# A change to a kernel

A Trainium2 kernel in Tile for eight cores. Each change is traced through the code before it is run; then its result is given, and at the end why.

## The inputs

From the reference program:

~~~python
kernel_name = 'mk_xattn_ffn_d2_seqx_r4_316195'
~~~

The reference program's inputs, by name, type and shape, before any split over the cores:

~~~text
x: bfloat16 [16, 112, 256]
ctx_1024: bfloat16 [16, 375, 256]
L0_xattn_Wq: bfloat16 [256, 256]
L0_xattn_bq: bfloat16 [256]
L0_xattn_Wk: bfloat16 [256, 256]
L0_xattn_bk: bfloat16 [256]
L0_xattn_Wv: bfloat16 [256, 256]
L0_xattn_bv: bfloat16 [256]
L0_xattn_Wo: bfloat16 [256, 256]
L0_xattn_bo: bfloat16 [256]
L0_ffn_classifier_weight: bfloat16 [40, 256]
L0_ffn_e_score_correction_bias: bfloat16 [40]
L0_ffn_gate_up_proj: bfloat16 [40, 256, 256]
L0_ffn_down_proj: bfloat16 [32, 256, 128]
L1_xattn_Wq: bfloat16 [256, 256]
L1_xattn_bq: bfloat16 [256]
L1_xattn_Wk: bfloat16 [256, 256]
L1_xattn_bk: bfloat16 [256]
L1_xattn_Wv: bfloat16 [256, 256]
L1_xattn_bv: bfloat16 [256]
L1_xattn_Wp: bfloat16 [256, 256]
L1_xattn_bp: bfloat16 [256]
L1_ffn_w_gate: bfloat16 [704, 256]
L1_ffn_w_up: bfloat16 [704, 256]
L1_ffn_w_down: bfloat16 [256, 704]
~~~

## The kernel

This version passes the check below.

~~~python
from concourse import bass, mybir
AF = mybir.ActivationFunctionType
OP = mybir.AluOpType
AX = mybir.AxisListType
BF = mybir.dt.bfloat16
F16 = mybir.dt.float16
F32 = mybir.dt.float32
F32R = mybir.dt.float32r
I32 = mybir.dt.int32
NT = 112
H = 256
NC = 384
NE = 32
FF = 704
MAGIC = 4194304.0
TIE = 1.0 + 2.0 ** -21
SHIFT = (3.0, 16.0)
SAFE = ((0.03, 6e4), (1e-25, 1e30))
def input_shard_spec():
    s = ("core_a", "core_b", "hbm")
    return {"x": (s, None, None), "ctx_1024": (s, None, None),
            "L1_ffn_w_gate": (s, None), "L1_ffn_w_up": (s, None), "L1_ffn_w_down": (s, None)}
def kernel(tc, ins, outs):
    nc = tc.nc
    V, S, G, T = nc.vector, nc.scalar, nc.gpsimd, nc.tensor
    out = outs[0]
    with (
        tc.sbuf_pool(name="cst", bufs=1) as cst,
        tc.sbuf_pool(name="wk", bufs=2) as wk,
        tc.sbuf_pool(name="wk3", bufs=2) as wk3,
        tc.tile_pool(name="ps_s", bufs=2, space=bass.MemoryType.PSUM) as ps_s,
        tc.tile_pool(name="ps_o", bufs=1, space=bass.MemoryType.PSUM) as ps_o,
        tc.tile_pool(name="ps_g", bufs=3, space=bass.MemoryType.PSUM) as ps_g,
        tc.tile_pool(name="ps_w", bufs=1, space=bass.MemoryType.PSUM) as ps_w,
        tc.tile_pool(name="ps_a", bufs=1, space=bass.MemoryType.PSUM) as ps_a,
    ):
        def ps(pool, dt=F32):
            n = 512 if dt in (F32, F32R) else 1024
            return pool.tile([128, n], dt, tag="t", name="ps")
        onesf = cst.tile([128, 128], F32, name="onesf")
        G.memset(onesf[:], 1.0)
        identf = cst.tile([128, 128], F32, name="identf")
        G.affine_select(out=identf[:], in_=onesf[:], compare_op=OP.is_equal, fill=0.0, base=0,
                        pattern=[[-1, 128]], channel_multiplier=1)
        ident = cst.tile([128, 128], F16, name="ident")
        V.tensor_copy(out=ident[:], in_=identf[:])
        identb = cst.tile([128, 128], BF, name="identb")
        V.tensor_copy(out=identb[:], in_=identf[:])
        oneb = cst.tile([128, 1], BF, name="oneb")
        V.memset(oneb[:], 1.0)
        mhalf = cst.tile([128, 1], F32, name="mhalf")
        V.memset(mhalf[:], -0.5)
        ma = cst.tile([128, 1], F32, name="ma")
        mb = cst.tile([128, 1], F32, name="mb")
        cmask = cst.tile([128, 1], F32, name="cmask")
        G.affine_select(out=ma[:], in_=onesf[:, 0:1], compare_op=OP.is_ge, fill=0.0, base=111,
                        pattern=[[0, 1]], channel_multiplier=-1)
        G.affine_select(out=mb[:], in_=onesf[:, 0:1], compare_op=OP.is_ge, fill=0.0, base=-121,
                        pattern=[[0, 1]], channel_multiplier=1)
        V.tensor_tensor(out=cmask[:], in0=ma[:], in1=mb[:], op=OP.add)
        pidx = cst.tile([128, 1], I32, name="pidx")
        G.iota(pidx[:], pattern=[[0, 1]], base=0, channel_multiplier=1)
        pand = cst.tile([128, 1], I32, name="pand")
        V.tensor_single_scalar(out=pand[:], in_=pidx[:], scalar=16, op=OP.bitwise_and)
        pf = cst.tile([128, 1], F32, name="pf")
        V.tensor_copy(out=pf[:], in_=pand[:])
        qmask = cst.tile([128, 2, 2], F32, name="qmask")
        for L, sc in ((0, 0.25), (1, -0.25)):
            last_const = V.tensor_scalar(out=qmask[:, L, 1:2], in0=pf[:], scalar1=sc / 16.0, scalar2=None, op0=OP.mult)
            V.tensor_scalar(out=qmask[:, L, 0:1], in0=pf[:], scalar1=-sc / 16.0, scalar2=sc, op0=OP.mult, op1=OP.add)
        selc = cst.tile([128, 32], F32, name="selc")
        G.tensor_tensor(out=selc[:], in0=identf[:, 0:32], in1=identf[:, 32:64], op=OP.add)
        sel = cst.tile([128, 32], F16, name="sel")
        G.tensor_copy(out=sel[:], in_=selc[:])
        x_in = []
        for b in range(2):
            t = cst.tile([NT, H], BF, name=f"xin{b}")
            nc.scalar.dma_start(out=t[:], in_=ins["x"][b])
            x_in.append(t)
        ctxT = cst.tile([128, 2, 2, NC], BF, name="ctxT")
        def ld_ctx(b):
            c = ins["ctx_1024"][b]
            nc.sync.dma_start_transpose(out=ctxT[:, :, b, 0:368], in_=c[0:368, :])
            nc.sync.dma_start_transpose(out=ctxT[:, :, b, 368:384], in_=c[359:375, :])
        wqT, wkT, woT = {}, {}, {}
        wvT = cst.tile([128, 2, 512], BF, name="wvT")
        def ld_w(dst, name):
            nc.sync.dma_start_transpose(out=dst, in_=ins[name][:, :])
        for L in range(2):
            wqT[L] = cst.tile([128, 2, H], BF, name=f"wqT{L}")
            wkT[L] = cst.tile([128, 2, H], BF, name=f"wkT{L}")
            woT[L] = cst.tile([128, 2, H], BF, name=f"woT{L}")
        p0, p1 = "L0_xattn_", "L1_xattn_"
        wnat = {}
        every = [cst.tile([128, 8, H], BF, name=f"every{b}") for b in range(2)]
        for i, n in enumerate((p0 + "Wk", p0 + "Wq", p0 + "Wv", p1 + "Wv", p0 + "Wo")):
            t = every[i // 4][:, 2 * (i % 4):2 * (i % 4) + 2, :]
            q = nc.scalar if n in (p0 + "Wk", p0 + "Wq") else nc.sync
            q.dma_start(out=t, in_=ins[n].rearrange("(a p) h -> p a h", p=128))
            wnat[n] = t
            if n == p0 + "Wq":
                ld_ctx(0)
        ld_ctx(1)
        wcn = cst.tile([40, H], BF, name="wcn")
        nc.sync.dma_start(out=wcn[:], in_=ins["L0_ffn_classifier_weight"][:, :])
        wcT = cst.tile([128, 2, 40], BF, name="wcT")
        fw_n = cst.tile([88, 2, H], BF, name="fw_n")
        fw_d = cst.tile([128, 176], BF, name="fw_d")
        def ld_ffn():
            nc.sync.dma_start(out=fw_n[:, 0, :], in_=ins["L1_ffn_w_gate"][:, :])
            nc.sync.dma_start(out=fw_n[:, 1, :], in_=ins["L1_ffn_w_up"][:, :])
            for q in range(4):
                nc.sync.dma_start(out=fw_d[q * 32:(q + 1) * 32, :], in_=ins["L1_ffn_w_down"][:, q * 176:(q + 1) * 176])
        ld_ffn()
        bcol = cst.tile([128, 4, 2], BF, name="bcol")
        bqc = cst.tile([128, 4, 2], F32, name="bqc")
        bob = cst.tile([NT, 2, H], BF, name="bob")
        bof = [cst.tile([NT, H], F32, name=f"bof{L}") for L in range(2)]
        ebias = cst.tile([NT, 40], BF, name="ebias")
        def ld_bias():
            for i, n in enumerate((p0 + "bq", p0 + "bv", p1 + "bq", p1 + "bv")):
                G.dma_start(out=bcol[:, i, :], in_=ins[n].rearrange("(m p) -> p m", p=128))
            for i, n in enumerate((p0 + "bo", p1 + "bp")):
                G.dma_start(out=bob[:, i, :],
                                    in_=ins[n].rearrange("(o h) -> o h", o=1).broadcast_to([NT, H]))
            G.dma_start(
                out=ebias[:],
                in_=ins["L0_ffn_e_score_correction_bias"].rearrange("(o h) -> o h", o=1).broadcast_to([NT, 40]),
            )
            V.tensor_copy(out=bqc[:], in_=bcol[:])
        def bias_loads():
            yield 0, 0.1
            ld_bias()
            yield 0, 0
        def out_bias(L, pool):
            p = ps(pool)
            for m in range(2):
                T.matmul(p[:NT, :H], bcol[:, 2 * L + 1, m:m + 1].broadcast_to([128, NT]), woT[L][:, m, :],
                         start=m == 0, stop=m == 1)
            V.tensor_tensor(out=bof[L][:], in0=p[:NT, :H], in1=bob[:, L, :], op=OP.add)
        gu = ins["L0_ffn_gate_up_proj"].rearrange("e i h -> (e i) h")
        dn = ins["L0_ffn_down_proj"].rearrange("e h i -> (e h) i")
        wgu, wdn = [], []
        for g in range(8):
            t = cst.tile([128, 2, 1024], BF, name=f"wgu{g}")
            nc.sync.dma_start_transpose(out=t[:], in_=gu[g * 1024:(g + 1) * 1024, :])
            wgu.append(t)
            t = cst.tile([128, 1, 1024], BF, name=f"wdn{g}")
            nc.sync.dma_start_transpose(out=t[:], in_=dn[g * 1024:(g + 1) * 1024, :])
            wdn.append(t)
            if g == 1:
                ld_w(wkT[1][:], p1 + "Wk")
                ld_w(wqT[1][:], p1 + "Wq")
                ld_w(woT[1][:], p1 + "Wp")
        kT = {}
        vt = {}
        e_t = {}
        for L in range(2):
            for b in range(2):
                kT[L, b] = cst.tile([128, 2, NC], F32R if L == 0 else F16, name=f"kT{L}{b}")
        for b in range(2):
            v = cst.tile([128, 3, 32, 17], F16, name=f"v{b}")
            V.memset(v[:, 0:2, :, 16:17], 1.0)
            V.tensor_copy(out=v[:, 2, :, 16], in_=cmask[:].broadcast_to([128, 32]))
            vt[b] = v
        for b in range(2):
            t = cst.tile([128, 2, 12 * 224 + 16], BF, name=f"e{b}")
            G.memset(t[:, :, 12 * 224:], 0.0)
            e_t[b] = t
        whl = [cst.tile([NT, 128], F16, name=f"whl{b}") for b in range(2)]
        for b in range(2):
            V.memset(whl[b][:, 64:128], 0.0)
        def layernorm(x, sx, hl):
            st = wk.tile([NT, 6], F32, name="st" + sx, bufs=1)
            mv = wk.tile([NT, 2], F32, name="mv" + sx, bufs=1)
            rs = wk.tile([NT, 2], F32, name="rs" + sx, bufs=1)
            V.bn_stats(out=st[:], in_=x[:])
            V.bn_aggr(out=mv[:], in_=st[:])
            V.tensor_scalar(out=rs[:, 0:1], in0=mv[:, 1:2], scalar1=1e-5, scalar2=None, op0=OP.add)
            G.tensor_tensor(out=rs[:, 1:2], in0=rs[:, 0:1], in1=mhalf[:NT, :], op=OP.pow)
            xn = wk.tile([NT, H], F32, name="xn" + sx, bufs=1)
            xh = wk.tile([NT, 2, H], F16, name="xh" + sx, bufs=1)
            def norm(o):
                V.tensor_scalar(out=o, in0=x[:], scalar1=mv[:, 0:1], scalar2=rs[:, 1:2],
                                op0=OP.subtract, op1=OP.mult)
            if hl:
                norm(xh[:, 0, :])
            norm(xn[:])
            if hl:
                V.tensor_tensor(out=xh[:, 1, :], in0=xn[:], in1=xh[:, 0, :], op=OP.subtract)
            return xn, xh
        def transposed(src, pool, dt=F16, nb=4, dst=None):
            p = ps(pool, dt)
            for i in range(nb):
                T.transpose(p[:, i * NT:(i + 1) * NT], src[:, i * 128:(i + 1) * 128],
                            (ident if dt == F16 else identb)[:NT, :NT])
            V.tensor_copy(out=dst[:, 0:nb * NT], in_=p[:, 0:nb * NT])
        class Interleaver:
            def __init__(self):
                self.t, self.done, self.streams = 0.0, {}, []
                self.warm_pool = None
            def add(self, prio, gen):
                self.streams.append([prio, len(self.streams), gen, 0.0, None])
            def run(self):
                while self.streams:
                    self.streams.sort(key=lambda x: x[:2])
                    soonest, pick = None, None
                    for st in self.streams:
                        ready = st[3]
                        if st[4] is not None:
                            if st[4] not in self.done:
                                continue
                            ready = max(ready, self.done[st[4]])
                        if ready <= self.t:
                            pick = st
                            break
                        if soonest is None or ready < soonest:
                            soonest = ready
                    if pick is None:
                        assert soonest is not None
                        keep_warm(self.warm_pool, soonest - self.t, 2.2 if self.t else 1.45)
                        self.t = soonest
                        continue
                    pick[4] = None
                    try:
                        r = next(pick[2])
                    except StopIteration:
                        self.streams.remove(pick)
                        continue
                    if r[0] == "need":
                        pick[4] = r[1]
                        continue
                    self.t += r[0]
                    pick[3] = self.t + r[1]
                    for key, d in r[2] if len(r) > 2 else ():
                        self.done[key] = self.t + d
        zeros = cst.tile([128, 512], BF, name="zeros")
        V.memset(zeros[:], 0.0)
        def keep_warm(pool, gap, rate):
            n = int((gap - 0.1) * rate)
            if pool is None or n < 1:
                return
            p = ps(pool)
            for _ in range(n):
                T.matmul(p[:], zeros[:, 0:128], zeros[:], start=True, stop=True)
        def pe_w(name, dst, eng, pool):
            p = ps(pool, BF)
            pv = p[:, 0:512].rearrange("p (k r) -> p k r", k=2)
            for k in range(2):
                for a in range(2):
                    T.transpose(pv[:, k, a * 128:(a + 1) * 128], wnat[name][:, a, k * 128:(k + 1) * 128], identb[:])
            eng(out=dst, in_=pv)
        def kv_tile(L, b, m, pool, eng):
            p = ps(pool)
            for k in range(2):
                T.matmul(p[:, :NC], wkT[L][:, k, m * 128:(m + 1) * 128], ctxT[:, k, b, :],
                         start=k == 0, stop=k == 1)
            eng(out=kT[L, b][:, m, :], in_=p[:, :NC])
        def v_tile(b, blk, pool, on_act):
            p = ps(pool)
            for k in range(2):
                T.matmul(p[:], ctxT[:, k, b, blk * 128:(blk + 1) * 128], wvT[:, k, :],
                         start=k == 0, stop=k == 1)
            src, dst = p[:].rearrange("p (h d) -> p h d", d=16), vt[b][:, blk, :, 0:16]
            if blk == 2 and on_act:
                S.activation(out=dst, in_=src, func=AF.Copy, scale=cmask[:])
            elif blk == 2:
                V.tensor_scalar(out=dst, in0=src, scalar1=cmask[:], scalar2=None, op0=OP.mult)
            elif on_act:
                S.copy(out=dst, in_=src)
            else:
                V.tensor_copy(out=dst, in_=src)
        def setup0():
            yield 0, 4.9
            pe_w(p0 + "Wk", wkT[0][:], S.copy, ps_s)
            yield 0.45, 0.0
            pe_w(p0 + "Wq", wqT[0][:], V.tensor_copy, ps_s)
            yield 0.45, 0.5, [("wq", 0.7)]
            for m in range(2):
                kv_tile(0, 0, m, ps_s, S.copy)
                yield 0.5, 0.2, [(("k", 0, 0), 0.9)]
            pe_w(p0 + "Wv", wvT[:, :, 0:256], V.tensor_copy, ps_w)
            pe_w(p1 + "Wv", wvT[:, :, 256:512], S.copy, ps_s)
            yield 0.9, 1.0
            for blk in range(3):
                v_tile(0, blk, ps_s, False)
                yield 0.6, 0.2, [(("v", 0), 0.9)]
            yield "need", ("qk", 0, 0)
            pe_w(p0 + "Wo", woT[0][:], V.tensor_copy, ps_w)
            yield 0.4, 0.6
            out_bias(0, ps_w)
            yield 0.3, 0.0, [("wo", 0.8)]
        def setup1():
            yield "need", ("qk", 0, 0)
            p = ps(ps_w, BF)
            for k in range(2):
                T.transpose(p[:, k * 40:(k + 1) * 40], wcn[:, k * 128:(k + 1) * 128], identb[:40, :40])
            V.tensor_copy(out=wcT[:].rearrange("p k e -> p (k e)"), in_=p[:, 0:80])
            yield 0.1, 0.1, [("wc", 0.3)]
            for m in range(2):
                kv_tile(0, 1, m, ps_g, S.copy)
                yield 0.4, 0.3, [(("k", 0, 1), 0.9)]
            for blk in range(3):
                v_tile(1, blk, ps_g, True)
                yield 0.5, 0.4, [(("v", 1), 0.8)]
        def setup2():
            yield "need", "wo"
            yield "need", ("v", 1)
            yield 0, 0.5
            for b in range(2):
                for m in range(2):
                    kv_tile(1, b, m, ps_g, S.copy)
                    yield 0.65, 0.3, [(("k", 1, b), 0.7)]
            out_bias(1, ps_w)
            yield 0.3, 1.0
            yield from ffn_weights()
        rzall = cst.tile([NT, 2, 2, 16], F32, name="rzall")
        def safe_scores(L, b, qp, e, pool):
            dt, idt = (F16, ident) if L == 0 else (BF, identb)
            for m in range(2):
                for h in range(8):
                    j, par = h // 2, h % 2
                    p = ps(pool)
                    T.matmul(p[:NT, :NC], qp[32 * j:32 * j + 32, m, par, :], kT[L, b][32 * j:32 * j + 32, m, :],
                             start=True, stop=True, tile_position=(32 * j, 0))
                    nm = wk.tile([NT, 1], F32, name="nm")
                    V.tensor_reduce(out=nm[:], in_=p[:NT, :NC], axis=AX.X, op=OP.max, negate=True)
                    et = wk.tile([NT, NC], dt, name="et")
                    S.activation(out=et[:], in_=p[:NT, :NC], func=AF.Exp, bias=nm[:])
                    pt = ps(pool, dt)
                    for k in range(3):
                        T.transpose(pt[:, k * NT:(k + 1) * NT], et[:, k * 128:(k + 1) * 128], idt[:NT, :NT])
                    ev = e[:, m, j * 672:(j + 1) * 672].rearrange("p (k c) -> p k c", c=224)
                    V.tensor_copy(out=ev[:, :, par * NT:(par + 1) * NT],
                                  in_=pt[:, 0:3 * NT].rearrange("p (k c) -> p k c", c=NT))
        count = cst.tile([1, 1], I32, name="count")
        def guard():
            yield "need", ("av", 1, 1)
            yield 0, 2.5
            ok = wk.tile([NT, 2, 32], F32, name="ok", bufs=1)
            okc = wk.tile([NT, 1], F32, name="okc", bufs=1)
            okb = wk.tile([NT, 1], BF, name="okb", bufs=1)
            for L, (lo, hi) in enumerate(SAFE):
                r = rzall[:, L].rearrange("p b h -> p (b h)")
                V.tensor_scalar(out=ok[:, L], in0=r, scalar1=1.0 / hi, scalar2=None, op0=OP.is_ge)
                V.scalar_tensor_tensor(out=ok[:, L], in0=r, scalar=1.0 / lo, in1=ok[:, L], op0=OP.is_le, op1=OP.mult)
            V.tensor_reduce(out=okc[:], in_=ok[:].rearrange("p a h -> p (a h)"), axis=AX.X, op=OP.add)
            V.tensor_copy(out=okb[:], in_=okc[:])
            yield 0, 3.0
            p = ps(ps_w)
            T.matmul(p[0:1, 0:1], okb[:], oneb[:NT, :], start=True, stop=True)
            V.tensor_copy(out=count[:], in_=p[0:1, 0:1])
            yield 0.1, 0.0
        def attention(L, b, x, x_new, pool, pool_o, pools=None, safe=False):
            if L == 1:
                yield "need", ("x2", b)
            slack = {(0, 1): 1.3, (1, 0): 1.15}.get((L, b), 1.0)
            xn, xh = layernorm(x, f"a{b}", True) if L or safe else ln0[b]
            yield 0, (3.4 + 3.8 * (L == 0)) * slack
            yield "need", "wq"
            xT = wk.tile([128, 4 * NT], F16, name="xT")
            transposed(xh[:].rearrange("p a h -> p (a h)"), pool, dst=xT)
            yield 0.25, 0.7 * slack
            qp = wk.tile([128, 2, 2, NT], F32R if L == 0 else F16, name=f"qp{L}")
            pq = ps(pool)
            for m in range(2):
                o = pq[:, m * NT:(m + 1) * NT]
                for i in range(4):
                    T.matmul(o, wqT[L][:, i % 2, m * 128:(m + 1) * 128], xT[:, i * NT:(i + 1) * NT],
                             start=i == 0, stop=i == 3)
            for m in range(2):
                qi = V.scalar_tensor_tensor(
                    out=qp[:, m], in0=pq[:, m * NT:(m + 1) * NT].unsqueeze(1).broadcast_to([128, 2, NT]),
                    scalar=bqc[:, 2 * L, m:m + 1], in1=qmask[:, L, :].unsqueeze(2).broadcast_to([128, 2, NT]),
                    op0=OP.add, op1=OP.mult)
            q_done[L, b] = qi
            yield 0.45 + 0.3 * (L == 0), 1.1 * slack, [(("q", L, b), 1.0)]
            yield "need", ("k", L, b)
            e = e_t[b][:].bitcast(F16) if L == 0 else e_t[b][:]
            ev = [e[:, m, 0:12 * 224].rearrange("p (j k c) -> p j k c", j=4, k=3) for m in range(2)]
            po = ps(pool_o)
            if pool_o is ps_a:
                il.warm_pool = None
            def av(jp):
                for m in range(2):
                    for h in range(4 * jp, 4 * jp + 4):
                        j, par = h // 2, h % 2
                        hd = m * 8 + h
                        for k in range(3):
                            off = (j * 3 + k) * 224 + par * NT
                            T.matmul(po[:, hd * 17:(hd + 1) * 17], e[:, m, off:off + 128],
                                     vt[b][:, k, L * 16 + hd, :], start=k == 0, stop=k == 2)
            if safe:
                safe_scores(L, b, qp, e, pool)
                av(0)
                av(1)
            wide = pools is not None or pool is ps_g
            for jp in (() if safe else (1, 0)):
                js = (2 * jp, 2 * jp + 1)
                for ci, combo in enumerate((((0, 0), (0, 1)), ((1, 0), (1, 1)), ((0, 2), (1, 2)))):
                    sp = {j: ps(pools[(ci + jp) % 2] if pools else pool) for j in js}
                    for i, (m, k) in enumerate(combo):
                        for j in js:
                            T.matmul(sp[j][:, i * 224:(i + 1) * 224],
                                     kT[L, b][32 * j:32 * j + 32, m, k * 128:(k + 1) * 128],
                                     qp[32 * j:32 * j + 32, m].rearrange("p a c -> p (a c)"),
                                     start=True, stop=True, tile_position=(32 * j, 0))
                    for j in js:
                        m0, k0 = combo[0]
                        if m0 == combo[1][0]:
                            dst = ev[m0][:, j, 0:2, :]
                        else:
                            c0 = (j * 3 + 2) * 224
                            dst = e[:, :, c0:c0 + 224]
                        S.activation(out=dst, in_=sp[j][:, 0:448].rearrange("p (k c) -> p k c", c=224),
                                     func=AF.Exp, bias=-SHIFT[L])
                    yield 0.25 + 0.15 * (L == 0), (0.8 if wide else 1.2) * slack
                    if jp == 0 and ci == 1:
                        yield "need", ("v", b)
                        av(1)
                        yield 0.75, 0.0
            if not safe:
                yield 0, 1.0 * slack, [(("qk", L, b), 0.0)]
                av(0)
            pov = po[:NT, 0:272].rearrange("p (h d) -> p h d", d=17)
            rz = rzall[:, L, b, :]
            V.reciprocal(out=rz, in_=pov[:, :, 16])
            on = wk.tile([NT, H], F32, name="on")
            oh = wk.tile([NT, 2, H], F16, name="oh")
            V.tensor_tensor(out=on[:].rearrange("p (h d) -> p h d", d=16), in0=pov[:, :, 0:16],
                            in1=rz.unsqueeze(2).broadcast_to([NT, 16, 16]), op=OP.mult)
            S.copy(out=oh[:, 0, :], in_=on[:])
            V.tensor_tensor(out=oh[:, 1, :], in0=on[:], in1=oh[:, 0, :], op=OP.subtract)
            yield 0.7, 2.6 * slack, [(("av", L, b), 0.0)]
            yield "need", "wo"
            xb = wk.tile([NT, H], F32, name="xb")
            G.tensor_tensor(out=xb[:], in0=x[:], in1=bof[L][:], op=OP.add)
            oT = wk.tile([128, 4 * NT], F16, name="oT")
            transposed(oh[:].rearrange("p a h -> p (a h)"), pool, dst=oT)
            yield 0.25, 0.7 * slack
            pw = ps(pool)
            for i in range(4):
                T.matmul(pw[:NT, :H], oT[:, i * NT:(i + 1) * NT], woT[L][:, i % 2, :], start=i == 0, stop=i == 3)
            V.tensor_tensor(out=x_new[:], in0=pw[:NT, :H], in1=xb[:], op=OP.add)
            yield 0.45 + 0.4 * (L == 0), 0.0, [(("x1" if L == 0 else "x3", b), 0.7)]
        anchors, vanchors = [], []
        gate, mx, q_done = {}, {}, {}
        def gating(b, x):
            yield "need", ("x1", b)
            slack = 1.0 if b == 0 else 1.5
            xn, xh = layernorm(x, "m", True)
            yield 0, 3.6 * slack
            yield "need", "wc"
            xT = wk.tile([128, 4 * NT], F16, name="mxT")
            transposed(xh[:].rearrange("p a h -> p (a h)"), ps_s, dst=xT)
            mx[b] = xT
            yield 0.25, 0.6, [(("mxT", b), 0.6)]
            pl = ps(ps_s)
            for i in range(4):
                T.matmul(pl[:NT, :40], xT[:, i * NT:(i + 1) * NT], wcT[:, i % 2, :], start=i == 0, stop=i == 3)
            lg = pl[:NT, 0:40]
            sm = wk.tile([NT, 8], F32, name="sm")
            V.tensor_reduce(out=sm[:, 0:1], in_=lg, axis=AX.X, op=OP.max, negate=True)
            ex = wk.tile([NT, 40], F32, name="ex")
            S.activation(out=ex[:], in_=lg, func=AF.Exp, bias=sm[:, 0:1], accum_out=sm[:, 1:2])
            V.reciprocal(out=sm[:, 2:3], in_=sm[:, 1:2])
            bs = wk.tile([NT, 40], F32, name="bs")
            V.scalar_tensor_tensor(out=bs[:], in0=ex[:], scalar=sm[:, 2:3], in1=ebias[:], op0=OP.mult, op1=OP.add)
            m8 = wk.tile([NT, 8], F32, name="m8")
            V.max(out=m8[:], in_=bs[:])
            V.memset(m8[:, 6:8], -3e38)
            mr = wk.tile([NT, 40], F32, name="mr")
            V.match_replace(out=mr[:], in_to_replace=m8[:], in_values=bs[:], imm_value=-1e30)
            V.tensor_scalar(out=ex[:], in0=ex[:], scalar1=sm[:, 2:3], scalar2=1.25, op0=OP.mult, op1=OP.mult)
            w = wk.tile([NT, 40], F32, name="w")
            V.scalar_tensor_tensor(out=w[:], in0=mr[:], scalar=-1e29, in1=ex[:], op0=OP.is_le, op1=OP.mult)
            V.tensor_copy(out=whl[b][:, 0:32], in_=w[:, 0:32])
            V.tensor_tensor(out=whl[b][:, 32:64], in0=w[:, 0:32], in1=whl[b][:, 0:32], op=OP.subtract)
            V.tensor_reduce(out=sm[:, 3:4], in_=w[:, 32:40], axis=AX.X, op=OP.add)
            V.tensor_scalar(out=sm[:, 3:4], in0=sm[:, 3:4], scalar1=2.0, scalar2=None, op0=OP.mult)
            yield 0.15, 3.5 * slack
            pt = ps(ps_s, F16)
            T.transpose(pt[:, :NT], whl[b][:], ident[:NT, :NT])
            wT = wk.tile([128, NT], F16, name="wT")
            V.tensor_copy(out=wT[:], in_=pt[:, :NT])
            base = wk.tile([NT, H], F32, name="base")
            V.scalar_tensor_tensor(out=base[:], in0=xn[:], scalar=sm[:, 3:4], in1=x[:], op0=OP.mult, op1=OP.add)
            gate[b] = (xT, wT, base)
            yield 0.06, 0.0, [(("wT", b), 0.3)]
        def moe(x_new):
            acc = {}
            n = 4 * NT
            gu, act = {}, {}
            def weight(i):
                b, g = divmod(i, 8)
                pw = ps(ps_w)
                for e in range(4):
                    c = g * 4 + e
                    T.matmul(pw[:, e * NT:(e + 1) * NT], sel[:, c:c + 1].broadcast_to([128, 128]), gate[b][1][:],
                             start=True, stop=True)
                h = gu.pop(i)
                vanchors.append(V.tensor_tensor(out=h[:], in0=h[:], in1=pw[:, :n], op=OP.mult))
                hh = wk3.tile([128, n], F16, name="hh", bufs=3)
                S.copy(out=hh[:], in_=h[:])
                hl = wk3.tile([128, n], F16, name="hl", bufs=3)
                anchors.append(G.tensor_tensor(out=hl[:], in0=h[:], in1=hh[:], op=OP.subtract))
                act[i] = (hh, hl)
            def down(i):
                b, g = divmod(i, 8)
                if g == 0:
                    acc[b] = ps(ps_a)
                for e in range(4):
                    for k, t in enumerate(act[i]):
                        T.matmul(acc[b][:NT, :H], t[:, e * NT:(e + 1) * NT], wdn[g][:, 0, e * 256:(e + 1) * 256],
                                 start=g == 0 and e == 0 and k == 0, stop=g == 7 and e == 3 and k == 1)
                del act[i]
                if g == 7:
                    V.tensor_tensor(out=x_new[b][:], in0=acc[b][:NT, :H], in1=gate[b][2][:], op=OP.add)
                    return [(("x2", b), 0.7)]
                return []
            for i in range(18):
                b, g = divmod(i, 8)
                if 1 <= i < 17:
                    if (i - 1) % 8 == 0:
                        yield "need", ("wT", (i - 1) // 8)
                    weight(i - 1)
                    yield 0.25, 0.0, [(("h", i - 1), 2.5)]
                if i < 16:
                    if g == 0:
                        yield "need", ("mxT", b)
                    pp = [ps(ps_g), ps(ps_g)]
                    for u, p in enumerate(pp):
                        for e in range(4):
                            c = e * 256 + u * 128
                            for k in range(4):
                                T.matmul(p[:, e * NT:(e + 1) * NT], wgu[g][:, k % 2, c:c + 128],
                                         mx[b][:, k * NT:(k + 1) * NT], start=k == 0, stop=k == 3)
                            if u == 0 and e == 3:
                                sg = wk3.tile([128, n], F32, name="sg")
                                S.activation(out=sg[:], in_=p[:, :n], func=AF.Tanh, scale=0.5)
                            if e % 2:
                                yield 0.47, 0.0
                        if u == 0 and i == 9:
                            yield 1.1, 0.0, down(7)
                    t0 = wk3.tile([128, n], F32, name="t0", bufs=3)
                    V.scalar_tensor_tensor(out=t0[:], in0=sg[:], scalar=1.0, in1=pp[0][:, :n], op0=OP.add, op1=OP.mult)
                    V.tensor_tensor(out=t0[:], in0=t0[:], in1=pp[1][:, :n], op=OP.mult)
                    gu[i] = t0
                if i == 2:
                    yield "need", ("av", 0, 1)
                if i >= 2 and i != 9:
                    yield 1.1, 0.0 if i < 16 else 1.0, down(i - 2)
            il.warm_pool = ps_w
        def fq(src, dst, P, nb, pool, M, sx):
            n = nb * 16
            def b3(t):
                return t.rearrange("p (a c) -> p a c", c=16)
            am = pool.tile([P, nb], F32, name="fq_am" + sx)
            V.tensor_reduce(out=am[:], in_=b3(src), axis=AX.X, op=OP.max, apply_absolute_value=True)
            sc = pool.tile([P, nb], F32, name="fq_sc" + sx)
            V.tensor_scalar(out=sc[:], in0=am[:], scalar1=TIE / 6.0, scalar2=1e-12, op0=OP.mult, op1=OP.max)
            iv = pool.tile([P, nb], F32, name="fq_iv" + sx)
            V.reciprocal(out=iv[:], in_=sc[:])
            y = pool.tile([P, n], F32, name="fq_y" + sx)
            M.tensor_tensor(out=b3(y[:]), in0=b3(src), in1=iv[:].unsqueeze(2).broadcast_to([P, nb, 16]), op=OP.mult)
            u = pool.tile([P, n], F32, name="fq_u" + sx)
            S.activation(out=u[:], in_=y[:], func=AF.Abs, scale=MAGIC)
            V.scalar_tensor_tensor(out=y[:], in0=u[:], scalar=1.25 * MAGIC, in1=y[:], op0=OP.max, op1=OP.add)
            V.scalar_tensor_tensor(out=y[:], in0=u[:], scalar=1.25 * MAGIC, in1=y[:], op0=OP.max, op1=OP.subtract)
            V.tensor_scalar(out=sc[:], in0=am[:], scalar1=-1.0 / 6.0, scalar2=-1e-12, op0=OP.mult, op1=OP.min)
            M.tensor_tensor(out=b3(dst), in0=b3(y[:]), in1=sc[:].unsqueeze(2).broadcast_to([P, nb, 16]), op=OP.mult)
        wmine = cst.tile([128, 544], BF, name="wmine")
        wall = cst.tile([128, 8, 544], BF, name="wall")
        fT = [wall[:, :, u * 176:(u + 1) * 176].bitcast(F16).rearrange("p r (k c) -> p k r c", k=2) for u in range(2)]
        fdT = wall[:, :, 352:544].rearrange("p r (c h) -> p c r h", c=6)
        def ffn_weights():
            qn = cst.tile([88, 2, H], F16, name="qn")
            qd = cst.tile([128, 176], BF, name="qd")
            yield "need", ("h", 2)
            with tc.issue_after(vanchors[2].ins), tc.high_priority(offset=-400):
                fq(fw_n[:].rearrange("p a h -> p (a h)"), qn[:].rearrange("p a h -> p (a h)"), 88, 32, wk, G, "w")
                fq(fw_d[:], qd[:], 128, 11, wk, G, "w")
            dn_ = cst.tile([32, 768], BF, name="qdn")
            G.memset(dn_[:, FF:768], 0.0)
            for q in range(4):
                (V.tensor_copy if q % 2 else G.tensor_copy)(out=dn_[:, q * 176:(q + 1) * 176],
                                                            in_=qd[q * 32:(q + 1) * 32, :])
            yield 0, 18.0
            p = ps(ps_w, F16)
            for u in range(2):
                for k in range(2):
                    c = (u * 2 + k) * 88
                    T.transpose(p[:, c:c + 88], qn[:, u, k * 128:(k + 1) * 128], ident[:88, :88])
            V.tensor_copy(out=wmine[:, 0:352].bitcast(F16), in_=p[:, 0:352])
            yield 0.3, 0.5
            p = ps(ps_w, BF)
            for c in range(6):
                T.transpose(p[:, c * 32:(c + 1) * 32], dn_[:, c * 128:(c + 1) * 128], identb[:32, :32])
            V.tensor_copy(out=wmine[:, 352:544], in_=p[:, 0:192])
            yield 0.2, 1.0, [("wmine", 1.0)]
        def ffn_gather():
            G.tensor_copy(out=wall[:, 0, 0:1], in_=wdn[7][:, 0, 0:1])
            with tc.collective(replica_groups=[list(range(8))], shared_outs=[wall[:]], sems=1) as cc:
                (recv,) = cc.sems
                cc.remote_dma_broadcast_einops(wall[:], wmine[:], remote_sem=recv, repeat="R p f -> S p R f")
                cc.wait_inc(recv, 16, acquire=[wall[:]])
        mine = [cst.tile([NT, H], BF, name=f"mine{b}") for b in range(2)]
        def ffn(b, x, pools, slow_out=None):
            yield "need", ("x3", b)
            slack = 1.2 if b == 0 else 1.0
            xn, _ = layernorm(x, "f", False)
            xq = wk.tile([NT, H], F16, name="xq")
            fq(xn[:], xq[:], NT, 16, wk, V, "f")
            yield 0, 5.2 * slack
            xT = wk.tile([128, 2 * NT], F16, name="fxT")
            transposed(xq[:], ps_s, nb=2, dst=xT)
            yield 0.12, 0.5 * slack
            hq = wk.tile([NT, 768], BF, name="hq")
            V.memset(hq[:, FF:768], 0.0)
            for c in range(2):
                pp = []
                for wT_ in fT:
                    p = ps(pools[c])
                    for k in range(2):
                        T.matmul(p[:NT, :352], xT[:, k * NT:(k + 1) * NT], wT_[:, k, c * 4:(c + 1) * 4, :],
                                 start=k == 0, stop=k == 1)
                    pp.append(p)
                sg = wk.tile([NT, 352], F32, name="fsg")
                S.activation(out=sg[:], in_=pp[0][:NT, :352], func=AF.Tanh, scale=0.5)
                h = wk.tile([NT, 352], F32, name="fh")
                V.scalar_tensor_tensor(out=sg[:], in0=sg[:], scalar=1.0, in1=pp[0][:NT, :352],
                                       op0=OP.add, op1=OP.mult)
                V.scalar_tensor_tensor(out=h[:], in0=sg[:], scalar=0.5, in1=pp[1][:NT, :352],
                                       op0=OP.mult, op1=OP.mult)
                fq(h[:], hq[:, c * 352:(c + 1) * 352], NT, 22, wk, V, "f")
                yield 0.75, 2.0 * (slack - 1.0)
            yield 0, 8.0 * slack
            hT = wk.tile([128, 6 * NT], BF, name="hT")
            transposed(hq[:], ps_s, dt=BF, nb=6, dst=hT)
            yield 0.4, 0.7 * slack
            pd = ps(ps_s)
            for k in range(6):
                T.matmul(pd[:NT, :H], hT[:, k * NT:(k + 1) * NT], fdT[:, k, :], start=k == 0, stop=k == 5)
            V.tensor_tensor(out=(slow_out or mine[b])[:], in0=pd[:NT, :H], in1=x[:], op=OP.add)
            if slow_out:
                G.tensor_copy(out=mine[b][:], in_=slow_out[:])
            yield 0.7, 0.0
        xs = {(i, b): cst.tile([NT, H], F32, name=f"x{i}{b}") for i in range(1, 4) for b in range(2)}
        def gather():
            yield "need", "wmine"
            yield "need", ("h", 6)
            with tc.issue_after(anchors[6].ins):
                ffn_gather()
            yield 0, 0
        il = Interleaver()
        il.warm_pool = ps_a
        with tc.issue_after(last_const.ins):
            ln0 = [layernorm(x_in[b], f"a{b}", True) for b in range(2)]
        il.add(0, attention(0, 0, x_in[0], xs[1, 0], ps_g, ps_o))
        il.add(1, setup0())
        il.add(1.2, bias_loads())
        il.add(0.5, gating(0, xs[1, 0]))
        il.add(3, attention(0, 1, x_in[1], xs[1, 1], ps_s, ps_a))
        il.add(3.5, setup1())
        il.add(4, gating(1, xs[1, 1]))
        il.add(5, setup2())
        il.add(5.5, gather())
        il.add(6, attention(1, 1, xs[2, 1], xs[3, 1], ps_s, ps_o, (ps_s, ps_g)))
        il.add(7, attention(1, 0, xs[2, 0], xs[3, 0], ps_s, ps_o))
        il.add(8, ffn(1, xs[3, 1], (ps_s, ps_g)))
        il.add(8.5, guard())
        il.add(9, ffn(0, xs[3, 0], (ps_s, ps_s)))
        il.add(10, moe([xs[2, 0], xs[2, 1]]))
        with tc.manual_schedule(engines={mybir.EngineType.PE}):
            il.run()
        n_ok = nc.values_load(count[0:1, 0:1], min_val=0, max_val=NT * 64)
        with tc.If(n_ok < NT * 64):
            slow = Interleaver()
            slow.done.update({k: 0.0 for k in il.done if k == "wq" or k == "wo" or k == "wc" or k[0] in "kv"})
            for b in range(2):
                slow.add(b, attention(0, b, x_in[b], xs[1, b], ps_s, ps_o, safe=True))
                slow.add(2 + b, gating(b, xs[1, b]))
                slow.add(5 + b, attention(1, b, xs[2, b], xs[3, b], ps_s, ps_o, safe=True))
                slow.add(7 + b, ffn(b, xs[3, b], (ps_s, ps_s), xs[1, b]))
            slow.add(4, moe([xs[2, 0], xs[2, 1]]))
            slow.run()
        ov = out.rearrange("(r b) t h -> b t r h", b=2)
        for b in range(2):
            ev = every[b][:NT]
            with tc.collective(replica_groups=[list(range(8))], shared_outs=[ev], sems=1) as cc:
                (recv,) = cc.sems
                cc.remote_dma_broadcast_einops(ev, mine[b][:], remote_sem=recv, repeat="R p f -> S p R f")
                cc.wait_inc(recv, 16, acquire=[ev])
            nc.sync.dma_start(out=ov[b], in_=ev)
~~~

## The check

Each version is built for the chip and then run in the instruction-level simulator with its race detector on. The run must end, and the outputs must be finite and agree with the reference within bounds. A version can fail by a data race, a semaphore race, a deadlock, NaN or inf, wrong values, a read of memory that it has not written, or a refusal by the build. The simulator fills memory that was never written with NaN and refuses most reads of bytes that still belong to an earlier tile. Tile gives a tile its slot at its first write; tiles of one tag take their slots in the order in which the code first writes them, while other ready work may be reordered; a deadlock over slots is found when the kernel is built. The race detector takes semaphore waits and drains, with what follows from them, as order. Queue order serves between TensorE's matmuls and transposes, except in the row-tile case below; on another engine it does not order a compute instruction's write after an earlier compute instruction's read, whatever the distance. It also counts as data races, when nothing orders them, two engines on one PSUM bank and 32-partition quadrant, reads included; two matmuls from different row tiles of one tiling mode into one bank and quadrant; and two Pool instructions in which different Q7 cores both read or both write the same 16 partitions, the cores being counted from each operand's start partition. A wait on an engine's compute instruction covers its earlier compute instructions. Most reads of SBUF or PSUM bytes last written under another tensor's name are refused, padding included.

## Change 1, to the kernel above

~~~diff
--- before.py
+++ after.py
@@ -28,6 +28,7 @@
         tc.sbuf_pool(name="cst", bufs=1) as cst,
         tc.sbuf_pool(name="wk", bufs=2) as wk,
         tc.sbuf_pool(name="wk3", bufs=2) as wk3,
+        tc.tile_pool(name="dram", bufs=1, space=bass.MemoryType.DRAM) as dram,
         tc.tile_pool(name="ps_s", bufs=2, space=bass.MemoryType.PSUM) as ps_s,
         tc.tile_pool(name="ps_o", bufs=1, space=bass.MemoryType.PSUM) as ps_o,
         tc.tile_pool(name="ps_g", bufs=3, space=bass.MemoryType.PSUM) as ps_g,
@@ -118,7 +119,7 @@
         bof = [cst.tile([NT, H], F32, name=f"bof{L}") for L in range(2)]
         ebias = cst.tile([NT, 40], BF, name="ebias")
         def ld_bias():
-            for i, n in enumerate((p0 + "bq", p0 + "bv", p1 + "bq", p1 + "bv")):
+            for i, n in ((0, p0 + "bq"), (2, p1 + "bq"), (1, p0 + "bv"), (3, p1 + "bv")):
                 G.dma_start(out=bcol[:, i, :], in_=ins[n].rearrange("(m p) -> p m", p=128))
             for i, n in enumerate((p0 + "bo", p1 + "bp")):
                 G.dma_start(out=bob[:, i, :],
@@ -127,7 +128,6 @@
                 out=ebias[:],
                 in_=ins["L0_ffn_e_score_correction_bias"].rearrange("(o h) -> o h", o=1).broadcast_to([NT, 40]),
             )
-            V.tensor_copy(out=bqc[:], in_=bcol[:])
         def bias_loads():
             yield 0, 0.1
             ld_bias()
@@ -194,7 +194,7 @@
             for i in range(nb):
                 T.transpose(p[:, i * NT:(i + 1) * NT], src[:, i * 128:(i + 1) * 128],
                             (ident if dt == F16 else identb)[:NT, :NT])
-            V.tensor_copy(out=dst[:, 0:nb * NT], in_=p[:, 0:nb * NT])
+            return V.tensor_copy(out=dst[:, 0:nb * NT], in_=p[:, 0:nb * NT])
         class Interleaver:
             def __init__(self):
                 self.t, self.done, self.streams = 0.0, {}, []
@@ -274,7 +274,7 @@
             yield 0, 4.9
             pe_w(p0 + "Wk", wkT[0][:], S.copy, ps_s)
             yield 0.45, 0.0
-            pe_w(p0 + "Wq", wqT[0][:], V.tensor_copy, ps_s)
+            pe_w(p0 + "Wq", wqT[0][:], S.copy, ps_s)
             yield 0.45, 0.5, [("wq", 0.7)]
             for m in range(2):
                 kv_tile(0, 0, m, ps_s, S.copy)
@@ -354,12 +354,15 @@
         def attention(L, b, x, x_new, pool, pool_o, pools=None, safe=False):
             if L == 1:
                 yield "need", ("x2", b)
-            slack = {(0, 1): 1.3, (1, 0): 1.15}.get((L, b), 1.0)
+            slack = {(0, 1): 1.3, (1, 0): 1.1}.get((L, b), 1.0)
             xn, xh = layernorm(x, f"a{b}", True) if L or safe else ln0[b]
-            yield 0, (3.4 + 3.8 * (L == 0)) * slack
+            yield 0, (3.4 + 2.2 * (L == 0)) * slack
             yield "need", "wq"
             xT = wk.tile([128, 4 * NT], F16, name="xT")
-            transposed(xh[:].rearrange("p a h -> p (a h)"), pool, dst=xT)
+            tr = transposed(xh[:].rearrange("p a h -> p (a h)"), pool, dst=xT)
+            if (L, b, safe) == (0, 0, False):
+                with tc.issue_after(tr.ins):
+                    V.tensor_copy(out=bqc[:, 0:4:2, :], in_=bcol[:, 0:4:2, :])
             yield 0.25, 0.7 * slack
             qp = wk.tile([128, 2, 2, NT], F32R if L == 0 else F16, name=f"qp{L}")
             pq = ps(pool)
@@ -394,11 +397,14 @@
                 safe_scores(L, b, qp, e, pool)
                 av(0)
                 av(1)
-            wide = pools is not None or pool is ps_g
+            wide, turn = pools is not None or pool is ps_g, 0
             for jp in (() if safe else (1, 0)):
                 js = (2 * jp, 2 * jp + 1)
                 for ci, combo in enumerate((((0, 0), (0, 1)), ((1, 0), (1, 1)), ((0, 2), (1, 2)))):
-                    sp = {j: ps(pools[(ci + jp) % 2] if pools else pool) for j in js}
+                    sp = {}
+                    for j in js:
+                        sp[j] = ps(pools[turn % len(pools)] if pools else pool)
+                        turn += 1
                     for i, (m, k) in enumerate(combo):
                         for j in js:
                             T.matmul(sp[j][:, i * 224:(i + 1) * 224],
@@ -436,6 +442,7 @@
             xb = wk.tile([NT, H], F32, name="xb")
             G.tensor_tensor(out=xb[:], in0=x[:], in1=bof[L][:], op=OP.add)
             oT = wk.tile([128, 4 * NT], F16, name="oT")
+            pool = pool_o if (L, b) == (0, 0) else pool
             transposed(oh[:].rearrange("p a h -> p (a h)"), pool, dst=oT)
             yield 0.25, 0.7 * slack
             pw = ps(pool)
@@ -445,17 +452,20 @@
             yield 0.45 + 0.4 * (L == 0), 0.0, [(("x1" if L == 0 else "x3", b), 0.7)]
         anchors, vanchors = [], []
         gate, mx, q_done = {}, {}, {}
-        def gating(b, x):
+        wdr = [dram.tile([32, NT], F32, name=f"wdr{b}") for b in range(2)]
+        wring = [every[r // 2][:].rearrange("p a h -> p (a h)")[:, (r % 2) * 896:(r % 2 + 1) * 896].bitcast(F32)
+                 for r in range(4)]
+        def gating(b, x, dma=True):
             yield "need", ("x1", b)
             slack = 1.0 if b == 0 else 1.5
             xn, xh = layernorm(x, "m", True)
             yield 0, 3.6 * slack
             yield "need", "wc"
             xT = wk.tile([128, 4 * NT], F16, name="mxT")
-            transposed(xh[:].rearrange("p a h -> p (a h)"), ps_s, dst=xT)
+            transposed(xh[:].rearrange("p a h -> p (a h)"), ps_o, dst=xT)
             mx[b] = xT
             yield 0.25, 0.6, [(("mxT", b), 0.6)]
-            pl = ps(ps_s)
+            pl = ps(ps_o)
             for i in range(4):
                 T.matmul(pl[:NT, :40], xT[:, i * NT:(i + 1) * NT], wcT[:, i % 2, :], start=i == 0, stop=i == 3)
             lg = pl[:NT, 0:40]
@@ -479,27 +489,38 @@
             V.tensor_reduce(out=sm[:, 3:4], in_=w[:, 32:40], axis=AX.X, op=OP.add)
             V.tensor_scalar(out=sm[:, 3:4], in0=sm[:, 3:4], scalar1=2.0, scalar2=None, op0=OP.mult)
             yield 0.15, 3.5 * slack
-            pt = ps(ps_s, F16)
+            pt = ps(ps_o, F16)
             T.transpose(pt[:, :NT], whl[b][:], ident[:NT, :NT])
             wT = wk.tile([128, NT], F16, name="wT")
             V.tensor_copy(out=wT[:], in_=pt[:, :NT])
             base = wk.tile([NT, H], F32, name="base")
             V.scalar_tensor_tensor(out=base[:], in0=xn[:], scalar=sm[:, 3:4], in1=x[:], op0=OP.mult, op1=OP.add)
             gate[b] = (xT, wT, base)
-            yield 0.06, 0.0, [(("wT", b), 0.3)]
-        def moe(x_new):
+            yield 0.06, 0.3, [(("wT", b), 0.3)]
+            if not dma:
+                return
+            pc = ps(ps_o)
+            T.matmul(pc[:32, :NT], sel[:], wT[:], start=True, stop=True)
+            ws = wk.tile([32, NT], F32, name="ws", bufs=1)
+            V.tensor_copy(out=ws[:], in_=pc[:32, :NT])
+            nc.sync.dma_start(out=wdr[b][:], in_=ws[:])
+            yield 0.06, 0.0, [(("wd", b), 0.0)]
+        def moe(x_new, first=4):
             acc = {}
             n = 4 * NT
             gu, act = {}, {}
             def weight(i):
                 b, g = divmod(i, 8)
-                pw = ps(ps_w)
-                for e in range(4):
-                    c = g * 4 + e
-                    T.matmul(pw[:, e * NT:(e + 1) * NT], sel[:, c:c + 1].broadcast_to([128, 128]), gate[b][1][:],
-                             start=True, stop=True)
                 h = gu.pop(i)
-                vanchors.append(V.tensor_tensor(out=h[:], in0=h[:], in1=pw[:, :n], op=OP.mult))
+                if i < first:
+                    pw = ps(ps_w)
+                    for e in range(4):
+                        c = g * 4 + e
+                        T.matmul(pw[:, e * NT:(e + 1) * NT], sel[:, c:c + 1].broadcast_to([128, 128]), gate[b][1][:],
+                                 start=True, stop=True)
+                    vanchors.append(V.tensor_tensor(out=h[:], in0=h[:], in1=pw[:, :n], op=OP.mult))
+                else:
+                    (V if i >= 14 else G).tensor_tensor(out=h[:], in0=h[:], in1=wring[i % 4], op=OP.mult)
                 hh = wk3.tile([128, n], F16, name="hh", bufs=3)
                 S.copy(out=hh[:], in_=h[:])
                 hl = wk3.tile([128, n], F16, name="hl", bufs=3)
@@ -518,13 +539,25 @@
                     V.tensor_tensor(out=x_new[b][:], in0=acc[b][:NT, :H], in1=gate[b][2][:], op=OP.add)
                     return [(("x2", b), 0.7)]
                 return []
+            def fetch(i):
+                b, g = divmod(i, 8)
+                nc.sync.dma_start(out=wring[i % 4].rearrange("p (e t) -> p e t", e=4),
+                                  in_=wdr[b][g * 4:(g + 1) * 4, :].unsqueeze(0).broadcast_to([128, 4, NT]))
             for i in range(18):
                 b, g = divmod(i, 8)
                 if 1 <= i < 17:
                     if (i - 1) % 8 == 0:
                         yield "need", ("wT", (i - 1) // 8)
                     weight(i - 1)
-                    yield 0.25, 0.0, [(("h", i - 1), 2.5)]
+                    yield 0.25 * (i <= first), 0.0, [(("h", i - 1), 2.5)]
+                if i == 8 and first < 8:
+                    yield "need", ("wd", 1)
+                    for k in range(8, 11):
+                        fetch(k)
+                if first <= i + 3 < 16 and not 5 <= i <= 7:
+                    if i + 3 == first:
+                        yield "need", ("wd", 0)
+                    fetch(i + 3)
                 if i < 16:
                     if g == 0:
                         yield "need", ("mxT", b)
@@ -665,8 +698,8 @@
         il.add(4, gating(1, xs[1, 1]))
         il.add(5, setup2())
         il.add(5.5, gather())
-        il.add(6, attention(1, 1, xs[2, 1], xs[3, 1], ps_s, ps_o, (ps_s, ps_g)))
-        il.add(7, attention(1, 0, xs[2, 0], xs[3, 0], ps_s, ps_o))
+        il.add(6, attention(1, 1, xs[2, 1], xs[3, 1], ps_s, ps_o, (ps_s, ps_s, ps_g, ps_g)))
+        il.add(7, attention(1, 0, xs[2, 0], xs[3, 0], ps_s, ps_o, (ps_s, ps_s, ps_w)))
         il.add(8, ffn(1, xs[3, 1], (ps_s, ps_g)))
         il.add(8.5, guard())
         il.add(9, ffn(0, xs[3, 0], (ps_s, ps_s)))
@@ -679,10 +712,10 @@
             slow.done.update({k: 0.0 for k in il.done if k == "wq" or k == "wo" or k == "wc" or k[0] in "kv"})
             for b in range(2):
                 slow.add(b, attention(0, b, x_in[b], xs[1, b], ps_s, ps_o, safe=True))
-                slow.add(2 + b, gating(b, xs[1, b]))
+                slow.add(2 + b, gating(b, xs[1, b], False))
                 slow.add(5 + b, attention(1, b, xs[2, b], xs[3, b], ps_s, ps_o, safe=True))
                 slow.add(7 + b, ffn(b, xs[3, b], (ps_s, ps_s), xs[1, b]))
-            slow.add(4, moe([xs[2, 0], xs[2, 1]]))
+            slow.add(4, moe([xs[2, 0], xs[2, 1]], 16))
             slow.run()
         ov = out.rearrange("(r b) t h -> b t r h", b=2)
         for b in range(2):
~~~

### Trace

1. The hunks in order.
- A DRAM pool `dram` (bufs=1) is added.
- The bias DMAs are reordered, and the full `bqc` copy leaves `ld_bias`.
- `transposed` returns its copy. Wq is evacuated by `S.copy`.
- `attention` gets new delays. A strided `bqc` copy is issued under `issue_after(tr.ins)` for (0,0). Score tiles rotate over `pools` by `turn`. The tail of (0,0) moves to `pool_o`.
- `wdr[b]` [32,112] F32 is added in DRAM. `wring[0..3]` are F32 views on `every[0/1]`.
- `gating` moves from `ps_s` to `ps_o` and writes the summed weights through `ws` to `wdr`.
- `moe` takes `first`, multiplies by `wring[i % 4]` from i=4 on, and adds `fetch`.
- The layer-1 attentions get pool tuples of four and three. The slow path passes `False` and 16.

2. Is `bqc` written before it is read? The reads are `bqc[:, 2 * L, m:m + 1]`, so rows 0 and 2, and `0:4:2` writes exactly those. `bias_loads` yields 0.1 and runs `ld_bias` at t=0.1. Attention(0,0) waits for "wq": setup0 starts at 4.9, reaches 5.8 after two yields, and `done` is 6.5. The copy is therefore traced after the DMAs. Attention(0,1) becomes ready at 5.6*1.3 = 7.28. By then a K tile has run from 6.3 to 6.8 and stream 0 has traced its transpose at 6.8, so the copy precedes every reader. The edge from `tr` points forward in trace order on VectorE, and `tr` needs neither `bcol` nor `bqc`; no cycle.

3. Is `S.copy` legal for Wq? It reads bf16 PSUM and writes bf16 SBUF. The Trainium skill's PSUM page allows ScalarE reads of any dtype at element alignment. Closed.

4. Score tiles. Attention(1,0) has pools (s, s, w). The pairs are turns 0,1 = s,s; 2,3 = w,s; 4,5 = s,w; then s,s; w,s; s,w. No pair asks for two `ps_w` tiles, of which there is one. Attention(1,1) alternates s,s and g,g against two and three slots. The two j values are different row tiles, but each has its own tile and bank. Each pair is written and read before the next yield.

5. Could another holder of `ps_w` block it? `weight` (i<4), `out_bias`, `ffn_weights`, `guard` and `keep_warm` each allocate and finish within one chunk. None holds the bank over a yield.

6. `ps_o` has one slot. Attention(0,0) keeps `po` across yields until the `on` product; its transpose and `pw` follow in trace order. Gating(0) needs x1 of batch 0, after that. Attention(0,1) uses `ps_a`. Can gating(1) meet a held `po` of attention(1,0)? That stream needs x2 of batch 0, yielded by `down(7)` at i=9, and moe at i=8 has `yield "need", ("wd", 1)`, gating(1)'s last key. All of gating(1) is traced earlier. The two gatings may interleave, but each `ps_o` tile (transpose, `pl`, `pt`, `pc`) is consumed inside its chunk. Attention(1,0) begins at i=9, and x2 of batch 1 comes at i=17, at about 4.9 units per trip; its `po` ends in roughly 20 units, well before attention(1,1) allocates.

7. The matmul into `pc`: `sel` is [128,32] with ones at rows c and c+32, and `wT` is [128,112] with high parts in rows 0..31, low parts in 32..63 and zeros in the rest. `pc[c, t]` is hi+lo for expert c, the value the old broadcast matmul gave. Output is 32 partitions by 112 fp32, inside one bank. `ws` is written in full before the DMA, and its single slot makes batch 1 wait for the first DMA's read.

8. The DRAM round trip. `wdr[b]` is written whole, then rows g*4..g*4+3 are read with a zero partition step as [128,4,112]. The destination is 448 fp32 viewed as (e t), the same order as `h`, whose columns are e*NT+t. The skill's DMA page says two DMAs on one queue are not ordered and a completion wait is needed. `wdr` is a pool tile, so its read-after-write is tracked and gets a semaphore. 128*4 rows over 16 engines is far below the descriptor limit.

9. Ring geometry. `every[r//2]` has 2048 bf16 per partition. Views take 0:896 and 896:1792, so 448 fp32 each, starting at bytes 0 and 1792, both multiples of 4. Do they overwrite weights not yet used? `every[0]` holds Wk, Wq and both Wv; `every[1]` holds Wo in 0:512. The last reader, `pe_w(p0 + "Wo", ...)`, is traced before "wo". The first fetch needs ("wd",0), which needs x1 of batch 0, which needs "wo". All reads come first in trace order, and the writes carry a dependency on them.

10. Ring by hand, first=4.
- i=1: weight(0), wait for wd 0, fetch(4) to slot 0. i=2,3,4: fetch 5, 6, 7 to slots 1, 2, 3.
- i=5: weight(4) reads slot 0; no fetch. i=6,7: weight(5), weight(6); none.
- i=8: weight(7) reads slot 3, then fetch 8, 9, 10 to slots 0, 1, 2 and fetch(11) to slot 3. All four old contents have been read.
- i=9: weight(8) reads slot 0, fetch(12) refills it.
- i=12: weight(11), fetch(15). i=16: weight(15) reads slot 3.

Every ring read has one preceding fetch of the right (b, g): i=8 gives divmod (1,0), batch 1, rows 0..3.

11. Engines. The GpSimd multiply for 4≤i<14 takes `h` and `wring`, both SBUF, no PSUM, all starting at partition 0, so each Q7 core keeps its own partitions. The following subtract waits through `hh`, whose ScalarE copy waits for the multiply. For i≥14 VectorE has both inputs starting at partition 0, same quadrant. `vanchors` now gets entries only for i<`first`; `vanchors[2]` is used after ("h",2), so it exists. `anchors[6]` still exists.

12. Can the new waits close a circle? wd 1 needs attention(0,1) and setup1, neither of which needs moe. moe holds no `pp` at that yield, and `ps_a` has been taken only after ("av",0,1). `t0` has three slots; the tile of i waits for weight(i-3), traced before, whose fetch waits for weight(i-7). All edges point backwards.

13. Slow path. With first=16 neither fetch condition holds, and `i < first` is always true, so the ring is not read. `False` skips `wdr`. `po` in safe mode is consumed without a yield, so gating in `ps_o` does not meet it.

14. The last collectives write `every`. Remote writes must come after the local ring reads. `shared_outs=[ev]` names the same tile, so the collective's entry depends on its earlier accessors; the same mechanism guarded the Wk..Wo reads.

15. Space. PSUM stays 2+1+3+1+1 = 8 banks. SBUF with 32-byte rounding: cst 136000, wk single-buffered 8576+320+448, wk doubled 50880, wk3 14336; total 210560 against about 208 KiB. The new `ws` of 448 bytes fits, with about 2,200 left; coarser rounding of small tiles could narrow this.

16. Forecast: no fault was found. The riskiest new access is the DMA refilling `wring[i % 4]` while GpSimd may still read it. It closes because `weight(i - 1)` stands before `fetch(i + 3)` on the same slot, and trips 5 to 7 defer their fetches to i=8. What remains is the DRAM tile's handling and the 2-to-4-byte `bitcast`, both of ordinary form. The version is expected to pass.

Verdict before the run: it passes the check (chance of passing: 84 in 100).

### Result

The version passed the check.

## Why change 1 passed

A near version produced NaN or inf:

~~~text
concourse.bass_interp.WorkerFailure: Worker process crashed during simulation: 1 (exit code 1), 2 (exit code 1), 3 (exit code 1), 4 (exit code 1), 5 (exit code 1), 6 (exit code 1), 7 (exit code 1), 8 (exit code 1)
Worker 1 raised bass_rust.NonfiniteError: wdr0_250 has 57344 nan elements, 100%
(The other workers' errors are in this exception's `raised`, and on stderr.)
~~~

From that version to this one:

~~~diff
--- before.py
+++ after.py
@@ -505,5 +505,5 @@
             V.tensor_copy(out=ws[:], in_=pc[:32, :NT])
             nc.sync.dma_start(out=wdr[b][:], in_=ws[:])
-            yield 0.06, 0.0
+            yield 0.06, 0.0, [(("wd", b), 0.0)]
         def moe(x_new, first=4):
             acc = {}
@@ -546,6 +546,4 @@
             for i in range(18):
                 b, g = divmod(i, 8)
-                if first <= i + 3 < 16:
-                    fetch(i + 3)
                 if 1 <= i < 17:
                     if (i - 1) % 8 == 0:
@@ -553,4 +551,12 @@
                     weight(i - 1)
                     yield 0.25 * (i <= first), 0.0, [(("h", i - 1), 2.5)]
+                if i == 8 and first < 8:
+                    yield "need", ("wd", 1)
+                    for k in range(8, 11):
+                        fetch(k)
+                if first <= i + 3 < 16 and not 5 <= i <= 7:
+                    if i + 3 == first:
+                        yield "need", ("wd", 0)
+                    fetch(i + 3)
                 if i < 16:
                     if g == 0:
~~~

The easiest break is the order in which the code writes and reads `wdr`. Tile draws a dependency from accesses already traced, so a `fetch` traced before gating's `nc.sync.dma_start(out=wdr[b][:], in_=ws[:])` has no write to wait for.

In this version that DMA comes just before the key `("wd", b)`. At i=1, where i + 3 equals `first`, `yield "need", ("wd", 0)` holds moe back, and `yield "need", ("wd", 1)` does so at i=8. Each fetch therefore follows the whole write of its batch and gets a tracked wait.

The near version had no key and called `fetch(i + 3)` at the top of the trip. At i=1 that is `fetch(4)`, ahead even of the need for `("wT", 0)`. The message fits: 128 × 4 × 112 = 57344 elements of wdr0, 100% NaN. The rule is the check's: memory never written holds NaN.

The same lines cure a second fault that the near run did not reach (not run): `fetch(i + 3)` before `weight(i - 1)` refills slot (i - 1) % 4 before it is read, from i=5 on. Now `weight(i - 1)` comes first. Deferring 8, 9 and 10 to i=8 lets batch 0 proceed before batch 1's weights exist.

On a chip. No chip run of this version is shown, and a pass in the simulator leaves that open.

The trace in hindsight. The forecast was right. Step 10 decided it: its ring table and "wait for wd 0" recount correctly, as does step 15's 210560. Step 6 is false in one number: "about 4.9 units per trip" is 4 × 0.47 + 1.1 = 2.98 of moe's own time. Its "roughly 20 units" is fair: attention(1,0)'s own yields give about 15.8 from the x2 yield to the end of `po`, and waiting for moe's chunks to end raises that to about 19. About 19.9 of moe's own time lies between the two x2 yields, so its conclusion stands. Step 8 took "written whole, then rows" as given without tying it to the `wd` keys, and step 16 ranked the slot refill above the risk that the near run met. Step 14 and the DRAM tile and `bitcast` doubts in step 16 leaned on builder behaviour; the pass settles those for the checker.

To carry over. When data passes through a DRAM tile between interleaved generator streams, check that the writer's DMA is traced before every reader's, batch by batch, and that a ring slot's refill is traced after its last read.
